# A change to a kernel

A Trainium2 kernel in raw Bass. Each change is traced through the code before it is run; then its result is given, and at the end why.

## The inputs

From the reference program:

~~~python
kernel_name = 'mk_seq_postln_d1_jaxref_r4_0c1eed'
~~~

The reference program's inputs, by name, type and shape:

~~~text
L0_attn_x: float32 [2, 2048, 256]
L0_attn_Wd: float32 [256, 256]
L0_attn_bd: float32 [256]
L0_attn_Wi: float32 [256, 256]
L0_attn_bi: float32 [256]
L0_attn_gamma: float32 [256]
L0_attn_beta: float32 [256]
L0_ffn_Wg: float32 [8, 256]
L0_ffn_routing_bias: float32 [8]
L0_ffn_W1: float32 [8, 682, 256]
L0_ffn_W2: float32 [8, 682, 256]
L0_ffn_W3: float32 [8, 256, 682]
L0_ffn_Ws1: float32 [682, 256]
L0_ffn_Ws2: float32 [682, 256]
L0_ffn_Ws3: float32 [256, 682]
~~~

## The kernel

This version passes the check below. Parts that the changes do not touch are left out, as marked.

~~~python
from contextlib import ExitStack
import numpy as np
import concourse.bass as bass
from concourse import mybir
P = 128
ALU = mybir.AluOpType
ACT = mybir.ActivationFunctionType
F32 = mybir.dt.float32
F16 = mybir.dt.float16
U32 = mybir.dt.uint32
AX_X = mybir.AxisListType.X
I32 = mybir.dt.int32
# ... lines 13 to 15 left out
TB = 256
JB = TB // P
# ... lines 18 to 33 left out
def build(nc, xT, x_tok, small, wpack, out):
# ... lines 35 to 40 left out
    FC, REM, KD = dims(H, D)
    NC = FC + 1
# ... lines 43 to 46 left out
    NS = N // TB
# ... lines 48 to 53 left out
    DW = NC * D
    HVS = 4
    SLOTS = 3
# ... lines 57 to 74 left out
    assert HVS == 4 and NC == 6
# ... lines 76 to 84 left out
    with ctx:
        def sb(name, shape, dt):
            return ctx.enter_context(nc.sbuf_tensor(name, shape, dt))
        def sem(name):
            return ctx.enter_context(nc.semaphore(name))
# ... lines 90 to 161 left out
        xb = ([sb(f"xb{n}", [P, 2 * KD, TB], F16) for n in range(2)]
              + [sb(f"xb_odd{n}", [P, 2 * KD, TB], F16) for n in range(2)]
              + [sb(f"xb_tail{n}", [P, 2 * KD, TL], F16) for n in range(2)])
        sil = sb("sil", [P, SLOTS, TL], F32)
        g32 = sb("g32", [P, SLOTS, TL], F32)
        g_hi = sb("g_hi", [P, NC, TL], F16)
# ... lines 168 to 180 left out
        psC = ctx.enter_context(nc.psum_tensor("psC", [P, 2, 512], F32))
# ... lines 182 to 196 left out
        table_loaded = sem("table_loaded")
        dve_steps = sem("dve_steps")
        u_filled = [sem(f"u_filled{b}") for b in range(B)]
        residual_ready = sem("residual_ready")
        half_beta_ready = sem("half_beta_ready")
        shared_high_ready = sem("shared_high_ready")
        shared_low_ready = sem("shared_low_ready")
        states_ready = sem("states_ready")
        states_turned = sem("states_turned")
        states_read = sem("states_read")
        moments1_ready = sem("moments1_ready")
        moments2_ready = sem("moments2_ready")
        rstd1_ready = sem("rstd1_ready")
        rstd2_ready = sem("rstd2_ready")
        first_normed = sem("first_normed")
        y_ready = sem("y_ready")
        y_high_ready = sem("y_high_ready")
        y_low_ready = sem("y_low_ready")
        sums_ready = sem("sums_ready")
        centring_steps = sem("centring_steps")
        turned_weights_ready = sem("turned_weights_ready")
        beta_summed = sem("beta_summed")
        beta_part_ready = sem("beta_part_ready")
        parts_summed = sem("parts_summed")
        parts_copied = sem("parts_copied")
        parts_turned = sem("parts_turned")
        parts_ready = sem("parts_ready")
        gate_steps = sem("gate_steps")
        logits_ready = sem("logits_ready")
        largest_ready = sem("largest_ready")
        shifted_ready = sem("shifted_ready")
        weigh_steps = sem("weigh_steps")
        sums_of_exps_ready = sem("sums_of_exps_ready")
        inverses_ready = sem("inverses_ready")
        exps_ready = sem("exps_ready")
        early_steps = sem("early_steps")
        route_steps = sem("route_steps")
        mask_ready = sem("mask_ready")
        ranks_ready = sem("ranks_ready")
        blocks_ready = sem("blocks_ready")
        places_ready = sem("places_ready")
        pad_places_ready = sem("pad_places_ready")
        payload_ready = sem("payload_ready")
        scattered = [[sem(f"scattered{k}_{i}") for i in range(FLIGHT if k == 0 else 2)] for k in range(K)]
        pads_written = [sem(f"pads_written{e}") for e in range(E)]
        weight_set_ready = sem("weight_set_ready")
        first_high_ready = sem("first_high_ready")
        first_low_ready = sem("first_low_ready")
        rows_marked = sem("rows_marked")
        sets_free = sem("sets_free")
        xb_loaded = sem("xb_loaded")
        row_weights_loaded = sem("row_weights_loaded")
        spare_filled = sem("spare_filled")
        up_ready = sem("up_ready")
        silu_ready = sem("silu_ready")
        gated_ready = sem("gated_ready")
        gated_high_ready = sem("gated_high_ready")
        high_doubled = sem("high_doubled")
        gated_low_ready = sem("gated_low_ready")
        down_ready = sem("down_ready")
        down_read = sem("down_read")
        rows_stored = sem("rows_stored")
        rows_gathered = [sem(f"rows_gathered{q}") for q in range(GS)]
        lot_ready = sem("lot_ready")
        norm_steps = sem("norm_steps")
        groups_normed = sem("groups_normed")
        last_normed = sem("last_normed")
        pool_moments_ready = sem("pool_moments_ready")
        pool_lot_steps = sem("pool_lot_steps")
        pool_lot_ready = sem("pool_lot_ready")
        out_stored = sem("out_stored")
        def two_groups(rows):
            return rows.rearrange("p j d -> p d j")
        def pair_stats(stats, q):
            return stats[:, JB * q:JB * (q + 1), :].rearrange("p j c -> p (j c)")
        def chunk_bank(c, T):
            return c % HVS if T <= TB else 2 * (c % 2)
        def second_product(c, T):
            bank = chunk_bank(c, T)
            return psA[:, bank, TB:TB + T] if T <= TB else psA[:, bank + 1, 0:T]
# ... lines 277 to 284 stand in the diff
        beta = sm[:, OB:OB + D]
        rb = sm[:, OR:OR + E]
        bd = sm[:, OC:OC + 2]
        bi = sm[:, OC + 2:OC + 4]
        wg = sm[:, OGW:OGW + KD * E]
        gamma_cols = sm[:, OGC:OGC + KD]
        beta_cols = sm[:, OGC + KD:OGC + 2 * KD]
        HALF = 2 * KD * P
        wdi = sm[:, OW:SM].rearrange("p (m w k e) -> p m w k e", m=KD, w=2, k=KD)
        NCONST = 15
        WARM = 10
        steps = range(NSTEP)
        MP = MW // 4
        pieces = [(a * MP, MP) for a in range(4)] + [(MW, DW // 2), (MW + DW // 2, DW // 2)]
        UP_PIECES = 4
        def parts_of(w, a, m):
            return [(wa[w][:, i, a:a + m] if a < MW else w3[w][:, i, a - MW:a - MW + m]) for i in range(2)]
        def whole(a, m):
            return m if a + m < MW + DW else m - D
        LOW_ORDER = [*range(0, NSTEP, B), *range(1, NSTEP, B)]
        def low_rank(s):
            return LOW_ORDER.index(s) + 1
        def step_of(n):
            return B * (n % (NT // B) // JT) + n // (NT // B)
        def tok(s):
            return (s % B) * (N // B) + s // B * TT
        def counted(eng, sem_, value):
            eng.wait_ge(sem_, value)
            eng.sem_inc(passed, 1)
        def one_row(ap, t):
            return ap[:, bass.ds(t, 1), :].rearrange("p a d -> p (a d)")
        def one(ap, t):
            return ap[:, bass.ds(t, 1), :].rearrange("p a d -> p (a d)")
        moves_rows = (nc.sync, nc.scalar)
        def expert_row(eng, e):
            word = eng.value_load(blocks[0:1, bass.ds(e, 1)], min_val=1, max_val=(NG + 1) * FIELD ** 2 - 1)
            groups = eng.snap(word & (FIELD - 1), min_val=1, max_val=NT)
            first = eng.snap((word >> FIELD_BITS) & (FIELD - 1), min_val=0, max_val=NR)
            group = eng.snap(word >> (2 * FIELD_BITS), min_val=0, max_val=NG) if eng in moves_rows else None
            return eng.snap(groups >> 1), eng.snap(groups & 1), first, group
        def pair_rows(eng, p):
            if eng in moves_rows:
                return [expert_row(eng, 2 * p + w) for w in range(2)]
            word = eng.value_load(pairs[0:1, bass.ds(p, 1)], min_val=1, max_val=(NT + 1) * FIELD ** 2 - 1)
            first = eng.snap(word & (FIELD - 1), min_val=0, max_val=NR)
            n = [eng.snap((word >> FIELD_BITS) & (FIELD - 1), min_val=1, max_val=NT),
                 eng.snap(word >> (2 * FIELD_BITS), min_val=1, max_val=NT)]
            return [(eng.snap(n[0] >> 1), eng.snap(n[0] & 1), first, None),
                    (eng.snap(n[1] >> 1), eng.snap(n[1] & 1), eng.snap(first + ((n[0] + 1) >> 1)), None)]
        def early_slot(i):
            return 4 + (SA - i) % 2
        def late_slot(i):
            return (i - S1) % 2
        def expert_blocks(eng, w, row, run):
            full, odd, first, group = row
            turns = eng.snap((full + 1) >> 1)
            def rows_from(n):
                return None if group is None else group + JB * n
            with eng.If(full > 0):
                with eng.Fori(0, turns) as i:
                    run(TB, first + 2 * i, rows_from(2 * i), 2 * w)
                    left = eng.snap(full - 2 * i)
                    with eng.If(left > 1):
                        run(TB, first + (2 * i + 1), rows_from(2 * i + 1), 2 * w + 1)
            with eng.If(odd > 0):
                run(TL, eng.snap(first + full), None if group is None else eng.snap(group + JB * full), 4 + w)
        def blocks_until(eng, e):
            full, odd, first, _ = expert_row(eng, e)
            return eng.snap(eng.snap(first + full) + odd)
        FINISH = [[S1 + q for q in OWN[i]] + list(range(sum(EXTRA[:i]), sum(EXTRA[:i + 1]))) for i in range(S2)]
        LOTS = [i for i in range(S2) if FINISH[i]]
        POOL_LOT = len(LOTS) - 2
        ORDER = []
        for i in range(S2):
            ORDER += [q for q in dict.fromkeys([S1 + i] + FINISH[i]) if q not in ORDER]
        assert sorted(ORDER) == list(range(NS))
        def experts(eng, run, first=None):
            with eng.Fori(0, E // 2) as p:
                pair = pair_rows(eng, p)
                for w in range(2):
                    if first:
# ... lines 366 to 368 left out
        def _(sp):
# ... lines 370 to 379 left out
            def room_for(b):
                if not isinstance(b, int):
                    counted(sp, xb_loaded, LOADS * b)
                    counted(sp, up_ready, NC * (b - 1))
# ... lines 384 to 386 left out
                if b > 1:
                    sp.wait_ge(up_ready, NC * (b - 1))
# ... lines 389 to 456 left out
        def _(pool):
# ... lines 458 to 481 left out
            pool.sem_inc(gated_low_ready, SLOTS)
# ... lines 483 to 495 left out
            def rstd2(s):
                b = s % B
                pool.wait_ge(moments2_ready, s + 1)
                if s >= B:
                    pool.wait_ge(y_ready, s - B + 1)
                pool.wait_ge(rstd1_ready, s + 1)
                t.add(pool.tensor_scalar(ve[:, :], stat2[b][:, :, 2], 1.0 / D, LN_EPS / 4.0, ALU.mult, ALU.add))
                t.add(pool.tensor_scalar(nm2[:, :], stat2[b][:, :, 1], -1.0, 1.0, ALU.mult, ALU.mult))
                t.wait()
                t.add(pool.tensor_tensor(rs2[b][:, :], ve[:, :], neg_half[:, 0:JT], ALU.pow))
                t.wait()
                pool.tensor_tensor(nb2[b][:, :], nm2[:, :], rs2[b][:, :], ALU.mult).then_inc(rstd2_ready, 1)
            def logits(s):
                b, g0 = s % B, tok(s) // P
                scaled, summed, normed_ = (gate_parts[:, n, :, :] for n in range(3))
                pool.wait_ge(parts_ready, s + 1)
                pool.wait_ge(rstd2_ready, s + 1)
                g = gate_tally
                g.add(pool.tensor_tensor(scaled, parts[:, b, :, E:2 * E],
                                         rs1[b][:, :].unsqueeze(2).to_broadcast([P, JT, E]), ALU.mult))
                g.wait()
                g.add(pool.tensor_tensor(summed, scaled, parts[:, b, :, 0:E], ALU.add))
                g.wait()
                g.add(pool.tensor_tensor(normed_, summed, rs2[b][:, :].unsqueeze(2).to_broadcast([P, JT, E]),
                                         ALU.mult))
                g.wait()
                pool.tensor_tensor(gate[:, g0:g0 + JT, :], normed_, rb.unsqueeze(1).to_broadcast([P, JT, E]),
                                   ALU.add).then_inc(logits_ready, 1)
            gate_tally = Tally(pool, gate_steps)
            def add_x(s):
                b = s % B
                pool.wait_ge(u_filled[b], 16 * (s // B))
                pool.dma_start(u[b], x_tok[tok(s):tok(s) + TT, :].rearrange("(j p) d -> p j d", p=P),
                               accum_op=ALU.add).then_inc(x_loaded[b], 16)
            def add_beta(s):
                pool.wait_ge(first_x_loaded[s], 16)
                pool.tensor_tensor(u[s], u[s], half_beta[:, :].unsqueeze(1).to_broadcast([P, JT, D]), ALU.add)\
                    .then_inc(residual_ready, 1)
            def fetch(n):
                pool.dma_start(stage[:, :], wpack[n]).then_inc(weights_loaded, 16)
            def high_part(t, w, a, m):
                t.add(pool.tensor_scalar(parts_of(w, a, m)[0], stage[:, a:a + m], WS, 1.0, ALU.mult, ALU.mult))
                t.add(pool.tensor_scalar(stage[:, a:a + m], stage[:, a:a + m], WS, 1.0, ALU.mult, ALU.mult))
            def low_part(t, w, a, m):
                hi, lo = parts_of(w, a, m)
                full = whole(a, m)
                t.add(pool.tensor_tensor(lo[:, 0:full], stage[:, a:a + full], hi[:, 0:full], ALU.subtract))
                if full < m:
                    t.add(pool.tensor_scalar(stage[:, a + full:a + m], stage[:, a + full:a + m], low_row[:, 0:1], 1.0,
                                             ALU.mult, ALU.mult))
                    t.add(pool.tensor_scalar(lo[:, full:m], hi[:, full:m], low_sign[:, 0:1], 1.0,
                                             ALU.mult, ALU.mult))
                    t.wait()
                    t.add(pool.tensor_tensor(lo[:, full:m], stage[:, a + full:a + m], lo[:, full:m], ALU.subtract))
            pool.tensor_scalar(half_beta[:, :], beta, 0.5, 1.0, ALU.mult, ALU.mult).then_inc(half_beta_ready, 1)
            pool.wait_ge(half_beta_ready, 1)
            pool.wait_ge(states_ready, 1)
            add_beta(0)
            pool.wait_ge(states_ready, 2)
            add_beta(1)
            pool.wait_ge(xT_loaded[B], 16)
            fetch(0)
            for s in steps:
                rstd1(s)
                if B <= s + 1 < NSTEP:
                    add_x(s + 1)
                if s:
                    logits(s - 1)
                rstd2(s)
                if s == NSTEP - 1:
                    logits(s)
                if s == len(pieces):
                    pool.wait_ge(shared_low_ready, len(pieces) + len(MIXED))
                    fetch(1)
            def shift():
                pool.wait_ge(largest_ready, 1)
                pool.tensor_tensor(ex[:, :, :], gate[:, :, :], top[:, :, 0:1].to_broadcast([P, NT, E]), ALU.subtract)\
                    .then_inc(shifted_ready, 1)
            def weigh():
                t = Tally(pool, weigh_steps)
# ... lines 576 to 581 stand in the diff
                t.wait()
                t.add(pool.tensor_tensor(twos_w, fours_w[:, :, 0:2], fours_w[:, :, 2:4], ALU.add))
                t.wait()
                pool.tensor_tensor(es[:, :].unsqueeze(2), twos_w[:, :, 0:1], twos_w[:, :, 1:2], ALU.add)\
                    .then_inc(sums_of_exps_ready, 1)
                t.add(pool.tensor_scalar(ex[:, :, :], ex[:, :, :], 1.0 / WS, 1.0, ALU.mult, ALU.mult))
                t.wait()
                pool.wait_ge(inverses_ready, 1)
                pool.tensor_tensor(y_weights, ex[:, :, :], es[:, :].unsqueeze(2).to_broadcast([P, NT, E]), ALU.mult)\
                    .then_inc(payload_ready, 1)
            def convert_step(t, n, w, i):
                a, m = pieces[i // 2]
                if i == 0:
                    pool.wait_ge(weights_loaded, 16 * n + 16)
                if i % 2 == 0:
                    high_part(t, w, a, m)
                else:
                    t.wait()
                    low_part(t, w, a, m)
                if i == 2 * len(pieces) - 1:
                    t.wait()
                    pool.sem_inc(weight_set_ready, 1)
            def conversion(n):
                return Tally(pool, convert_steps, 3 * len(pieces) + 3, n - 2)
            def convert(n, w):
                t = conversion(n)
                for i in range(2 * len(pieces)):
                    convert_step(t, n, w, i)
            pool.wait_ge(products_ready, 4 * NSTEP)
            pool.wait_ge(states_turned, 2 * NSTEP)
            pool.wait_ge(first_normed, NSTEP)
            pool.sem_inc(sets_free, 1)
            pool.wait_ge(rows_marked, 8)
            shift()
            weigh()
            pool.wait_ge(places_ready, 1)
            pool.wait_ge(payload_ready, 1)
            pool.wait_ge(spare_filled, 16)
            def pad_rows(e):
                for j in range(JB):
                    pool.indirect_dma_start(
                        out=xs, out_offset=bass.IndirectOffsetOnAxis(ap=pad_at[:, e, j:j + 1], axis=0),
                        in_=zeros[:, :], in_offset=None, bounds_check=NG * P - 1, oob_is_err=False)\
                        .then_inc(pads_written[e], 16)
            def scatter_first(beside):
                for n in range(NT):
                    if n % JT == 0:
                        pool.wait_ge(y_low_ready, low_rank(B * (n % (NT // B) // JT) + n // (NT // B)))
                    if n >= FLIGHT:
                        pool.wait_ge(scattered[0][n % FLIGHT], 16 * (n // FLIGHT))
                    pool.indirect_dma_start(
                        out=xs, out_offset=bass.IndirectOffsetOnAxis(ap=place[:, 0, n:n + 1], axis=0),
                        in_=y_rows[:, n, :], in_offset=None).then_inc(scattered[0][n % FLIGHT], 16)
                    beside(n)
            def scatter(k, flight, beside=None):
                for n in range(NT):
                    if n >= flight:
                        landed = n - flight
                        pool.wait_ge(scattered[k][landed % 2], 16 * (landed // 2 + 1))
                    pool.indirect_dma_start(
                        out=xs, out_offset=bass.IndirectOffsetOnAxis(ap=place[:, k, n:n + 1], axis=0),
                        in_=y_rows[:, n, :], in_offset=None).then_inc(scattered[k][n % 2], 16)
                    if beside:
                        beside(n)
            def convert_beside(e, first, fetched):
                t = conversion(e + 1)
                def step(n):
                    if n == first and e >= 2:
                        counted(pool, down_ready, blocks_until(pool, e - 2) + SA)
                    if 0 <= n - first < 2 * len(pieces):
                        convert_step(t, e + 1, e % 2, n - first)
                    if n == fetched:
                        fetch(e + 2)
                return step
            second = convert_beside(1, 20, NT - 1)
            def second_beside(n):
                if n == 17:
                    pool.wait_ge(first_low_ready, len(pieces) + len(MIXED))
                    fetch(2)
                second(n)
# ... lines 662 to 721 left out
        def _(act):
# ... lines 723 to 754 left out
            def copy_sums(s):
# ... lines 756 to 758 left out
                act.activation(part_rows[:, :], psC[:, 0, P * (s % B):P * (s % B + 1)], ACT.Identity,
                               bias=beta_part[:, 0:1]).then_inc(parts_copied, 1)
            def copy_parts(s):
# ... lines 762 to 764 left out
                act.activation(parts[:, s % B, :, :],
                               psC[:, 1, P * (s % B):P * (s % B + 1)]
# ... lines 767 to 773 left out
            def chunk_steps(g, T):
                def silu(c):
                    act.wait_ge(up_ready, NC * g + c + 1)
                    act.wait_ge(gated_ready, NC * g + c + 1 - SLOTS + HVS)
                    n = P if c < FC else R2
                    r0 = 0 if c < FC else R2
                    act.activation(sil[r0:r0 + n, c % SLOTS, 0:T], psA[0:n, chunk_bank(c, T), 0:T], ACT.Silu,
                                   scale=1.0 / (XS * WS)).then_inc(silu_ready, 1)
                def high(c):
                    act.wait_ge(gated_ready, NC * g + c + 1 + HVS)
                    n = P if c < FC else R2
                    act.activation(g_hi[0:n, c, 0:T], gated_rows(g, c, 0, n, T), ACT.Copy).then_inc(gated_high_ready, 1)
                    if c == FC:
                        act.wait_ge(gated_high_ready, NC * g + c + 1)
# ... lines 788 to 793 left out
            act.activation(beta_part[:, 0:1], psC[:, 1, 3 * P:3 * P + 1], ACT.Copy).then_inc(beta_part_ready, 1)
# ... lines 795 to 825 left out
            def ffn_block(g, T=TB, beside=None):
                silu, high = chunk_steps(g, T)
                silu(0)
                for c in range(1, NC):
# ... lines 830 to 833 left out
                high(NC - 1)
# ... lines 835 to 856 left out
            def first_high_beside(g):
                def step(c):
                    if g == 2 and c == 1:
                        first_high(0)
                    elif g in (3, 4) and c in (1, 3):
                        first_high(2 * g - 5 + c // 2)
                    elif g == 5 and c == 1:
# ... lines 864 to 874 left out
            def norm_groups(lot, part):
                if part == 0 and lot >= POOL_LOT:
                    act.wait_ge(pool_lot_ready, lot - POOL_LOT + 1)
                elif part == 0:
# ... lines 879 to 886 left out
            def store(lot):
# ... lines 888 to 892 left out
                for run in [[q for q in pairs if q >= S1], [q for q in pairs if q < S1]]:
                    if run:
                        q, m = run[0], len(run)
                        act.dma_start(out[q * TB:(q + m) * TB, :].rearrange("(j p) d -> p j d", p=P),
# ... lines 897 to 911 left out
        def _(pe):
# ... lines 913 to 950 left out
            def weight_sums(n):
                if n:
                    pe.wait_ge(centring_steps, KD + 1)
                for k in range(KD):
                    rhs = centred[:, k * E:(k + 1) * E] if n else wg[:, k * E:(k + 1) * E]
                    last = pe.matmul(psC[:, 1, 2 * P + n * E:2 * P + (n + 1) * E], ones32[:, :], rhs,
                                     start=(k == 0), stop=(k == KD - 1))
                last.then_inc(sums_ready, 1)
            def beta_sum():
                pe.wait_ge(turned_weights_ready, 1)
                for k in range(KD):
                    for j in range(JT):
                        last = pe.matmul(psC[Q * j:Q * (j + 1), 1, 3 * P:3 * P + 1], turned_weights[:, 0, k, :],
                                         half_beta_cols[:, k:k + 1], start=(k == 0), stop=(k == KD - 1))
                last.then_inc(beta_summed, 1)
            def gate_sums(s):
# ... lines 967 to 969 left out
                for n, src in enumerate((xt[s % XT], st[b])):
                    for k in range(KD):
                        for j in range(JT):
                            last = pe.matmul(psC[Q * j:Q * (j + 1), 0, P * b:P * (b + 1)],
# ... lines 974 to 976 left out
            def turn_parts(s):
# ... lines 978 to 980 left out
                pe.transpose(psC[:, 1, P * (s % B):P * (s % B + 1)], part_rows[:, :], ident[:, :])\
                    .then_inc(parts_turned, 1)
            def ranks():
                pe.wait_ge(mask_ready, 1)
                m = mask_h[:, :, :].rearrange("p t e -> p (t e)")
                pe.matmul(psC[:, 1, 0:NT * E], tri[:, :], m, start=True, stop=True)
                pe.matmul(psC[:, 1, NT * E:2 * NT * E], ones[:, :], m, start=True, stop=True).then_inc(ranks_ready, 1)
            def up(w, g, chunks, T=TB, slot=0, beside=None):
# ... lines 989 to 996 left out
                for c in chunks:
                    if T <= TB:
                        before = c - 4 if c >= 4 else (c + 4 if c + 4 < NC else c) - NC
                    else:
                        before = c - 2 if c >= 2 else (-1 if c == 0 else TAIL_BANK - NC)
                    pe.wait_ge(gated_ready, NC * g + before + 1 + HVS)
                    if c == (TAIL_BANK if T <= TB else TAIL_BANK // 2):
# ... lines 1004 to 1010 left out
            def down(w, g, T=TB):
                W3 = w3[w][:, :, :].rearrange("p s (c d) -> p s c d", d=D)
                for c in range(NC):
                    pe.wait_ge(gated_low_ready, NC * g + c + 1 + SLOTS)
# ... lines 1015 to 1025 left out
            def ffn_block(w, g, T=TB, slot=0, between=None, beside=None):
                up(w, g, range(NC), T, slot, beside)
# ... lines 1028 to 1041 left out
            def read_first(word, c):
# ... lines 1043 to 1046 left out
                elif c == 1:
                    nc.regs_alu(first, word, FIELD - 1, ALU.bitwise_and)
                    nc.regs_alu(first, first, SA, ALU.add)
                elif c == 2:
                    nc.regs_alu(odd, n, 1, ALU.bitwise_and)
                    nc.regs_alu(past, n, 1, ALU.logical_shift_right)
                elif c == 3:
                    nc.regs_alu(past, past, first, ALU.add)
            def read_second(word, c):
# ... lines 1056 to 1059 left out
                elif c == 1:
                    nc.regs_alu(odd, n, 1, ALU.bitwise_and)
                    nc.regs_alu(past, n, 1, ALU.logical_shift_right)
                elif c == 2:
                    nc.regs_alu(past, past, first, ALU.add)
            def expert_turns(w, beside):
                with pe.If_lt(first_of[w][pe.engine], past_of[w][pe.engine]):
                    first = pe.snap(first_of[w], donate=True, min_val=SA, max_val=SA + NR)
                    past = pe.snap(past_of[w], donate=True, min_val=SA, max_val=SA + NR)
                    with pe.Fori(first, past, 2) as g:
                        ffn_block(w, g, TB, 2 * w, beside=beside)
                        odd = pe.snap(g + 1)
                        with pe.If(odd < past):
                            ffn_block(w, odd, TB, 2 * w + 1, beside=beside)
# ... lines 1074 to 1077 left out
            for _ in range(WARM - 1):
                pe.matmul(psC[:, 0, :], ones[:, :], zeros[:, 0:D].bitcast(F16), start=True, stop=True)
# ... lines 1080 to 1121 left out
            assert E // 2 <= NC
# ... lines 1123 to 1138 left out
        def _(dve):
# ... lines 1140 to 1207 left out
            def shared_low(i):
# ... lines 1209 to 1214 left out
                if full < m:
                    dve.wait_ge(shared_low_ready, i + 1)
                    for r, end in MIXED:
                        dve.tensor_copy(lo[r:end, full:m], hi[r:end, full:m]).then_inc(shared_low_ready, 1)
            def centre_first():
                dve.wait_ge(sums_ready, 1)
                for k in range(KD):
                    c.add(dve.scalar_tensor_tensor(turned_weights[:, 0, k, 0:E], psC[:, 1, 2 * P:2 * P + E], -1.0 / D,
# ... lines 1223 to 1228 left out
            def centre_second():
# ... lines 1230 to 1232 left out
                for k in range(KD):
                    ins = dve.scalar_tensor_tensor(turned_weights[:, 1, k, E:2 * E], psC[:, 1, 2 * P + E:2 * P + 2 * E],
# ... lines 1235 to 1267 left out
            def inverses():
                dve.wait_ge(sums_of_exps_ready, 1)
                dve.reciprocal(es[:, :], es[:, :]).then_inc(inverses_ready, 1)
            def count():
                dve.wait_ge(mask_ready, 1)
                dve.wait_ge(ranks_ready, 1)
                t.add(dve.tensor_copy(tot[:, :, :], psC[:, 1, NT * E:2 * NT * E].rearrange("p (t e) -> p e t", e=E)))
                t.wait()
                t.add(dve.tensor_tensor_scan(inc[:, :, :].rearrange(flat), seg[:, :, :].rearrange(flat),
                                             tot[:, :, :].rearrange(flat), 0.0, ALU.mult, ALU.add))
                t.wait()
                t.add(dve.tensor_scalar(cnt_i[:, 0, :], inc[:, :, NT - 1], 1.0, P - 1.0, ALU.mult, ALU.add))
                t.wait()
                t.add(dve.tensor_single_scalar(cnt_i[:, 1, :], cnt_i[:, 0, :], P.bit_length() - 1,
                                               ALU.logical_shift_right))
                t.wait()
                t.add(dve.tensor_scalar(ngroup, cnt_i[:, 1, :], float(JB), None, ALU.max))
                t.wait()
                t.add(dve.tensor_tensor_scan(upto, one8[:, :], ngroup, 0.0, ALU.mult, ALU.add))
                t.wait()
                t.add(dve.tensor_tensor(start, upto, ngroup, ALU.subtract))
                t.add(dve.tensor_tensor(inc[:, :, :], tot[:, :, :], inc[:, :, :], ALU.subtract))
                t.wait()
            def block_counts():
                t.add(dve.tensor_copy(cnt_i[:, 2, :], ngroup))
                t.wait()
                t.add(dve.tensor_single_scalar(cnt_i[:, 1, :], cnt_i[:, 2, :], 1, ALU.logical_shift_right))
                t.wait()
                t.add(dve.tensor_copy(nblock, cnt_i[:, 1, :]))
                t.wait()
                t.add(dve.scalar_tensor_tensor(turns, nblock, 2.0 * JB, ngroup, ALU.mult, ALU.subtract))
                t.add(dve.tensor_tensor_scan(b_upto, one8[:, :], nblock, 0.0, ALU.mult, ALU.add))
                t.wait()
                t.add(dve.tensor_tensor(b_upto, b_upto, nblock, ALU.subtract))
            def block_words():
                t.wait()
                both = turns.rearrange("p (q w) -> p q w", w=2)
                t.add(dve.scalar_tensor_tensor(pair_n[:, :], both[:, :, 1], float(FIELD), both[:, :, 0],
                                               ALU.mult, ALU.add))
                t.add(dve.scalar_tensor_tensor(nblock, start, float(FIELD), b_upto, ALU.mult, ALU.add))
                t.wait()
                t.add(dve.scalar_tensor_tensor(pairs[:, :], pair_n[:, :], float(FIELD),
                                               b_upto.rearrange("p (q w) -> p q w", w=2)[:, :, 0],
                                               ALU.mult, ALU.add))
                t.wait()
                dve.scalar_tensor_tensor(blocks[:, :], nblock, float(FIELD), turns, ALU.mult, ALU.add)\
                    .then_inc(blocks_ready, 1)
            def place_keys():
                t.add(dve.scalar_tensor_tensor(inc[:, :, :], start.unsqueeze(2).to_broadcast([P, E, NT]), -float(P),
                                               inc[:, :, :], ALU.mult, ALU.add))
                t.wait()
                t.add(dve.tensor_tensor(key[:, :, :], inc[:, :, :].rearrange("p e t -> p t e"),
                                        psC[:, 1, 0:NT * E].rearrange("p (t e) -> p t e", e=E), ALU.subtract))
                t.wait()
                t.add(dve.scalar_tensor_tensor(key[:, :, :], key[:, :, :], BIG, mask_h[:, :, :], ALU.add, ALU.mult))
                t.wait()
            def largest_keys(lo, hi):
                for n in range(lo, hi):
                    ins = dve.max(top[:, n, :], key[:, n, :])
                t.add(ins)
            def places():
                t.wait()
                dve.tensor_scalar(place[:, :, :], top[:, :, 0:K].rearrange("p t k -> p k t"), -1.0, BIG,
                                  ALU.mult, ALU.add).then_inc(places_ready, 1)
            def pads():
                t.add(dve.scalar_tensor_tensor(tail, start, float(P), cnt_i[:, 0, :], ALU.mult, ALU.add))
                t.add(dve.tensor_scalar(limit, upto, float(P), None, ALU.mult))
                t.wait()
                t.add(dve.scalar_tensor_tensor(pad[:, :, :], tail.unsqueeze(2).to_broadcast([P, E, JB]), 1.0 - P,
                                               iota_r[:, :].unsqueeze(1).to_broadcast([P, E, JB]), ALU.add, ALU.add))
                t.wait()
                t.add(dve.tensor_tensor(past_limit[:, :, :], pad[:, :, :],
                                        limit.unsqueeze(2).to_broadcast([P, E, JB]), ALU.is_ge))
                t.wait()
                dve.scalar_tensor_tensor(pad_at[:, :, :], past_limit[:, :, :], BIG, pad[:, :, :], ALU.mult, ALU.add)\
                    .then_inc(pad_places_ready, 1)
            def first_low(i):
                a, m = pieces[i]
                hi, lo = parts_of(0, a, m)
                dve.wait_ge(first_high_ready, i + 1)
                if i == 0:
                    dve.wait_ge(sets_free, 1)
                full = whole(a, m)
                dve.scalar_tensor_tensor(lo, stage[:, a:a + m], WS, hi, ALU.mult, ALU.subtract)\
                    .then_inc(first_low_ready, 1)
                if full < m:
                    dve.wait_ge(first_low_ready, i + 1)
                    for r, end in MIXED:
# ... lines 1356 to 1362 stand in the diff
                    dve.scalar_tensor_tensor(gated_rows(g, c, 0, n, T), src, 1.0 / (XS * WS),
                                             sil[r0:r0 + n, c % SLOTS, 0:T], ALU.mult, ALU.mult).then_inc(gated_ready, 1)
                def low(c):
                    dve.wait_ge(gated_high_ready, NC * g + c + 1)
                    if c < FC:
                        rows = [(g_lo[:, c, 0:T], 0, P)]
                    else:
                        rows = [(g_hi[R2:R2 + Q, c, 0:T], 0, Q), (g_hi[Q:REM, c, 0:T], Q, REM)]
                    for dst, r, end in rows:
                        last = dve.tensor_tensor(dst, gated_rows(g, c, r, end, T), g_hi[r:end, c, 0:T], ALU.subtract)
                    last.then_inc(gated_low_ready, 1)
                return gated, low
            def ffn_block(g, T=TB, beside=None):
                gated, low = chunk_steps(g, T)
                for c in range(NC):
                    gated(c)
                    if beside:
                        beside(c)
                    if c:
                        low(c - 1)
                low(NC - 1)
                if beside:
                    beside(NC)
            gated_first, low_first = chunk_steps(0, TL)
            def add_shared(g, tiles):
                dve.wait_ge(down_ready, g + 1)
                for j, n in enumerate(tiles):
                    ins = dve.scalar_tensor_tensor(one(y, n), down_sum(j), 1.0 / WS, one(y, n), ALU.mult, ALU.add)
                ins.then_inc(down_read, 1)
            t = Tally(dve, dve_steps)
            dve.wait_ge(wdi_loaded[0], 16)
            centre_first()
            centre_second()
            dve.wait_ge(consts_ready, NCONST)
            for s, m in ((0, 0), (0, 1), (1, 0)):
                scan(s, m)
            dve.wait_ge(small_loaded, 16)
            for s in steps:
                first_norm(s)
                if s - 1 in (0, 2):
                    low_rows(s - 1)
                if s + 2 < NSTEP:
                    scan(s + 2, 0)
                if 1 <= s <= len(pieces):
                    shared_low(s - 1)
                if s == EARLY:
                    gated_first(0)
                    gated_first(1)
            t = Tally(dve, route_steps)
            def routed_beside(g):
                def step(c):
                    if g == 1 and c == 0:
                        mark_chosen()
                    elif g == 1 and c in (1, 2):
# ... lines 1417 to 1430 stand in the diff
                        first_low(0)
                    elif g == 3 and c < 2:
                        low_half(6, c)
                    elif g == 3 and c < 4:
                        low_half(1, c - 2)
                    elif g == 3 and c == 4:
                        block_words()
                    elif g == 3 and c == NC:
                        low_half(3, 0)
                        low_half(3, 1)
                    elif g == 4 and c < 2:
                        low_half(5, c)
                    elif g == 4 and c < 4:
                        low_half(7, c - 2)
                    elif g == 4 and c == 4:
                        pads()
                    elif g == 5 and c < 4:
                        first_low(1 + c)
                    elif g == 5 and c == NC:
                        first_low(5)
                return step
            def ahead_tiles(g):
                return range(JL * g, JL * (g + 1))
            low_first(1)
            gated_first(3)
            low_first(2)
            gated_first(4)
            largest_early()
            low_first(3)
            gated_first(5)
            low_first(4)
            low_first(5)
            largest_late()
            ties()
            add_shared(0, ahead_tiles(0))
            ffn_block(1, TL, beside=routed_beside(1))
            add_shared(1, ahead_tiles(1))
            for g in range(2, SA):
                ffn_block(g, TL, beside=routed_beside(g))
                add_shared(g, ahead_tiles(g))
            dve.wait_ge(blocks_ready, 1)
            experts(dve, lambda w, T, b, group, slot: ffn_block(b + SA, T))
            r = blocks_until(dve, E - 1)
            t = Tally(dve, norm_steps)
            def moments(lot, pairs, part=0, parts=2 * JT):
                if part == 0 and lot > 1:
                    dve.wait_ge(groups_normed, JB * sum(len(FINISH[i]) for i in LOTS[:lot - 1]))
                for n, q in list(enumerate(pairs))[part:part + parts]:
                    ins = dve.bn_stats(pair_stats(nstat[lot % 2], n), two_groups(y[:, q * JB:(q + 1) * JB, :]))
                return ins
            def inverse(lot, pairs):
                groups = [y[:, q * JB + j, :] for q in pairs for j in range(JB)]
                m = len(groups)
                nstat_, nv_, nr_, na_, nb_ = (n[lot % 2] for n in (nstat, nv, nr, na, nb))
                t.wait()
                v, r_, a, mean = nv_[:, 0:m], nr_[:, 0:m], na_[:, 0:m], nstat_[:, 0:m, 1]
                t.add(dve.tensor_scalar(v, nstat_[:, 0:m, 2], 1.0 / D, LN_EPS, ALU.mult, ALU.add))
                t.wait()
                t.add(dve.tensor_single_scalar(a.bitcast(I32), v.bitcast(I32), 1, ALU.logical_shift_right))
                t.wait()
                t.add(dve.tensor_scalar(r_.bitcast(I32), a.bitcast(I32), -1.0, float(0x5f3759df), ALU.mult, ALU.add))
                for _ in range(3):
                    t.wait()
                    t.add(dve.tensor_tensor(a, r_, r_, ALU.mult))
                    t.wait()
                    t.add(dve.scalar_tensor_tensor(a, a, -0.5, v, ALU.mult, ALU.mult))
                    t.wait()
                    t.add(dve.scalar_tensor_tensor(r_, a, 1.5, r_, ALU.add, ALU.mult))
                t.wait()
                dve.scalar_tensor_tensor(nb_[:, 0:m], mean, -1.0, r_, ALU.mult, ALU.mult).then_inc(lot_ready, 1)
            def last_groups(lot, pairs):
                groups = [y[:, q * JB + j, :] for q in pairs for j in range(JB)]
                m = len(groups)
                dve.wait_ge(pool_lot_ready, 2)
                for j in range(m // 2, m):
                    dve.tensor_scalar(groups[j], groups[j], nr[lot % 2][:, j:j + 1], nb[lot % 2][:, j:j + 1],
                                      ALU.mult, ALU.add).then_inc(last_normed, 1)
            def gathered(q):
                for m in range((K - 1) * NT + JB * q, (K - 1) * NT + JB * (q + 1)):
                    dve.wait_ge(rows_gathered[m % GS], 16 * (m // GS + 1))
# ... lines 1511 to 1532 left out
def pack(a):
    x = np.asarray(a["L0_attn_x"])
    B, T, D = x.shape
# ... lines 1536 to 1552 left out
    FC, REM, KD = dims(H, D)
# ... lines 1554 to 1580 left out
~~~

## The check

Each version is built for the chip and then run in the instruction-level simulator with its race detector on. The run must end, and the outputs must be finite and agree with the reference within bounds. A version can fail by a data race, a semaphore race, a deadlock, NaN or inf, wrong values, a read of memory that it has not written, or a refusal by the build. The simulator fills memory that was never written with NaN and refuses most reads of bytes that still belong to an earlier tile. The race detector takes semaphore waits and drains, with what follows from them, as order. Queue order serves between TensorE's matmuls and transposes, except in the row-tile case below; on another engine it does not order a compute instruction's write after an earlier compute instruction's read, whatever the distance. It also counts as data races, when nothing orders them, two engines on one PSUM bank and 32-partition quadrant, reads included; two matmuls from different row tiles of one tiling mode into one bank and quadrant; and two Pool instructions in which different Q7 cores both read or both write the same 16 partitions, the cores being counted from each operand's start partition. A wait on an engine's compute instruction covers its earlier compute instructions. Most reads of SBUF or PSUM bytes last written under another tensor's name are refused, padding included.

## Change 1, to the kernel above

~~~diff
--- before.py
+++ after.py
@@ -277,8 +277,10 @@
         def down_sum(j):
             return psB[:, j, 0:D] if j < JB else psA[:, TAIL_BANK, 0:D]
         def gated_rows(g, c, r, end, T):
-            if isinstance(g, int) and g < 2 or c % SLOTS == 0:
+            if isinstance(g, int) and g < 2 or c % SLOTS == 0 and T > TB:
                 return g32[r:end, c % SLOTS, 0:T]
+            if c % SLOTS == 0:
+                return psC[r:end, 0, TB:TB + T]
             return psC[r:end, c % SLOTS - 1, 0:T]
         block = ctx.enter_context(nc.Block())
         gamma = sm[:, OG:OG + D]
@@ -576,6 +578,7 @@
                 pool.wait_ge(exps_ready, 1)
                 pool.wait_ge(mask_ready, 1)
                 pool.wait_ge(y_ready, NSTEP - 1)
+                pool.wait_ge(gated_low_ready, 2 * NC + SLOTS)
                 t.add(pool.tensor_tensor(ex[:, :, :], ex[:, :, :], mask_h[:, :, :], ALU.mult))
                 t.wait()
                 t.add(pool.tensor_tensor(fours_w, ex[:, :, 0:K], ex[:, :, K:E], ALU.add))
@@ -1356,7 +1359,7 @@
                         dve.tensor_copy(lo[r:end, full:m], hi[r:end, full:m]).then_inc(first_low_ready, 1)
             def chunk_steps(g, T):
                 def gated(c):
-                    dve.wait_ge(gated_low_ready, NC * g + c + 1)
+                    dve.wait_ge(gated_low_ready, NC * g + c + 1 + (1 if c == 0 and T <= TB else 0))
                     dve.wait_ge(silu_ready, NC * g + c + 1)
                     r0, n = (0, P) if c < FC else (R2, R2)
                     src = second_product(c, T) if c < FC else psA[R2:P, chunk_bank(c, T), 0:T]
@@ -1417,14 +1420,14 @@
                         low_half(4, c - 1)
                     elif g == 1 and c == 3:
                         count()
-                    elif g == 1 and c == 4:
+                    elif g == 1 and c == NC:
                         place_keys()
-                    elif g == 1 and c == NC - 1:
                         largest_keys(0, NT // 2)
-                    elif g == 1 and c == NC:
-                        inverses()
+                    elif g == 2 and c == 0:
                         largest_keys(NT // 2, NT)
                         places()
+                    elif g == 2 and c == 1:
+                        inverses()
                     elif g == 2 and c == 4:
                         block_counts()
                     elif g == 2 and c == NC:
~~~

### Trace

1. The hunks, in order.
- `gated_rows`: slot 0 (`c % SLOTS == 0`, so c = 0 and 3) with `T <= TB` moves from `g32` to `psC[r:end, 0, TB:TB + T]`, the upper half of bank 0.
- `weigh` on Pool: new `pool.wait_ge(gated_low_ready, 2 * NC + SLOTS)`, value 15.
- DVE `gated`: the wait on `gated_low_ready` rises by 1 for `c == 0 and T <= TB`.
- `routed_beside`: `place_keys` and the first `largest_keys` go to g=1, c=NC; the second `largest_keys` and `places` to g=2, c=0; `inverses` to g=2, c=1.

2. New placement. Precedence gives `(int and g < 2) or (slot 0 and T > TB)`. The blocks run with `TL` have a tail bank and `JL` tiles, so TL > TB appears to hold; its definition is left out. They keep `g32`. Expert blocks with T = 256 now map: c=0 bank 0 columns 256:512, c=1 bank 0 columns 0:256, c=2 bank 1, c=3 bank 0 upper, c=4 bank 0 lower, c=5 bank 1. The range ends at 512 fp32, inside `psC` `[P, 2, 512]`. DVE writes it as F32, ACT reads it; `gated` for c=0 reads `second_product` from `psA` and `sil` from SBUF, one PSUM input. `low` reads one PSUM input. Operands are legal, and `gated(c)` writes the bytes before any read.

3. Who touches bank 0 in such a block? DVE: `gated(c)` writes, `low(c)` reads. ACT: `high(c)` reads `gated_rows(g, c, 0, n, T)` after `act.wait_ge(gated_ready, NC * g + c + 1 + HVS)`, which is the count of `gated(c)` itself. DVE order in `ffn_block`: gated0, gated1, low0, gated2, low1, gated3, low2, gated4, low3, gated5, low4, low5.

4. Meaning of the wait in `gated`. `gated_low_ready` starts at `SLOTS` = 3, and `low(c)` of block g brings it to 6g + c + 4. A wait for 6g + c + 1 therefore means `low(c - 3)` is complete. With the extra 1, `gated(0)` waits for 6g + 2, which is `low(4)` of block g-1. That `low` waited on `gated_high_ready` for `high(4)`, so the last ACT reader of bank 0 in the previous block is ordered before `gated(0)`. This pair is closed, and the value is reached earlier on the same queue, so no hang.

5. Is `gated(1)` ordered against `high(0)`? Take g = 10. `gated(0)` writes bank 0 columns 256:512 and raises `gated_ready`; `high(0)` may then read them on all 128 partitions. `gated(1)` writes bank 0 columns 0:256, 128 partitions. Its waits: `gated_low_ready` >= 62, `low(4)` of block 9, already met; `silu_ready` >= 62, `silu(1)`. It is issued before `low(0)`, the first DVE wait on `gated_high_ready` for `high(0)`. The only possible order is through ACT: a wait on `silu(1)` covers `high(0)` only if `high(0)` is issued earlier. The ACT block shows `silu(0)`, a loop over `range(1, NC)`, then `high(NC - 1)`; the loop body is left out.

6. Both orders of that body are tested. If `silu(c)` precedes `high(c - 1)`, `gated(1)` and `high(0)` run unordered on bank 0. The same holds for c=3,4: `high(3)` reads the upper half while `gated(4)` waits only for `low(1)` and `silu(4)`. If `high(c - 1)` precedes `silu(c)`, those two pairs close. Next pair: `high(1)` against `gated(3)`; `low(1)` precedes `gated(3)` on DVE and waits for `high(1)`, closed. `high(1)` reading while `low(0)` reads bank 0: `high(1)` waits for `gated(1)` only, `low(0)` waits for `high(0)` only, and `low(0)` is issued after `gated(1)`. ACT issues `high(1)` without any printed wait on `gated_low_ready`. So ACT reads columns 0:256 while DVE reads 256:512 of the same bank, whichever order the loop body has. The Trainium skill, "PSUM — Partial Sum Buffer", states that two engines on one bank and quadrant collide, read against read and at disjoint columns included; the check counts this as a race. `high(4)` against `low(3)` repeats it.

7. Routing moves. Pool waits for 15 = `low(5)` of block 1 (6 + 5 + 4), reached without `inverses`; `inverses` at g=2, c=1 then waits on `sums_of_exps_ready`, which Pool can now supply, no cycle. `place_keys` still reads `psC` bank 1 in block 1, before `gated(2)` of block 2 writes it on DVE; `t.wait()` in `place_keys` orders them. `count`, `place_keys`, `largest_keys`, `places` keep their order; `shift` reads `top` before `exps_ready`, and its ordering against `largest_keys` rests on unchanged or omitted lines.

8. Forecast. Steps 4 and 7 close. Step 6 leaves ACT and DVE unordered on `psC` bank 0 in every block with T = TB, first `gated(1)` against `high(0)` or else `low(0)` against `high(1)`. It should be reported as a data race at the first full expert block, before any value comparison.

Verdict before the run: it fails with a data race (chance of passing: 6 in 100).

### Result

The version failed with a data race.

~~~text
PsumBankConflict: PSUM bank conflict (core 0): DVE WRITE(psC) and the earlier Activation READ(psC) both use PSUM bank 6, partitions 0-31, and nothing orders them: the earlier instruction is Activation instruction #186 and engine DVE is only synchronized with Activation instructions through #185.
Prior Instruction I-4470 : ACT Activation wait:S[gated_ready]>=R[Activation_tmp_4467] out=[dt.float16@g_hi_set:[[2304, 128], [1, 256]]] in=[dt.float32@psC_set+256:[[1024, 128], [1, 256]], 0, 1, 0] func=ActivationFunctionType.Copy  update:S[gated_high_ready]++1
Current Instruction I-11303 : DVE TensorScalarPtr wait:S[silu_ready]>=R[DVE_tmp_11294] out=[dt.float32@psC_set:[[1024, 128], [1, 256]]] in=[dt.float32@psA_set+768:[[2048, 128], [1, 256]], 0.0009765625, dt.float32@sil_set+384:[[1152, 128], [1, 256]]] op0=AluOpType.mult reverse0=False op1=AluOpType.mult reverse1=False apply_transpose=False is_tensor_scalar_addr=False is_scalar_tensor_tensor=True is_tensor_tensor_scan=False negate_second_output=False  update:S[gated_ready]++1
~~~

## Trying a fix

Step 6 found this: its first branch is the reported pair. Activation #186, reading `psC_set+256`, is `high(0)`; the DVE write of `psC_set` is `gated(1)`, whose `silu_ready` wait covers only #185. Alternating banks by chunk also parts `low(0)` from `high(1)`, which one wait in `gated(1)` would not.

~~~diff
--- before.py
+++ after.py
@@ -280,6 +280,6 @@
             if isinstance(g, int) and g < 2 or c % SLOTS == 0 and T > TB:
                 return g32[r:end, c % SLOTS, 0:T]
-            if c % SLOTS == 0:
-                return psC[r:end, 0, TB:TB + T]
+            if T <= TB:
+                return psC[r:end, c % 2, TB * (c // 2 % 2):TB * (c // 2 % 2) + T]
             return psC[r:end, c % SLOTS - 1, 0:T]
         block = ctx.enter_context(nc.Block())
@@ -1360,5 +1360,5 @@
             def chunk_steps(g, T):
                 def gated(c):
-                    dve.wait_ge(gated_low_ready, NC * g + c + 1 + (1 if c == 0 and T <= TB else 0))
+                    dve.wait_ge(gated_low_ready, NC * g + c + 1 + (1 if c < 2 and T <= TB else 0))
                     dve.wait_ge(silu_ready, NC * g + c + 1)
                     r0, n = (0, P) if c < FC else (R2, R2)
~~~

`high(c)` now shares no bank with `gated(c + 1)` or `low(c - 1)`, and `low(c)` precedes `gated(c + 2)` on DVE. Bytes recur after four chunks, behind a wait for `low(c - 3)`. Across blocks, `gated(1)` reuses chunk 5's bytes and needs 6g + 3, which the widened term gives; that count is raised earlier on DVE, so no deadlock follows. Left-out readers of `psC` and faults in later blocks remain the risk. Chance of passing: 88 in 100.

The patched version passed the check.

The passing run bears out the bank split and the wait widened to `c < 2` together; neither hunk was run alone and the patched version was not run on a chip. The patch cures the fault: slot 0 stays in `psC` for T <= TB, and the routing hunks stay. With T <= TB, `gated(1)` now waits for `low(5)` of the previous block. Blocks with T > TB keep their placement.

## Why change 1 failed

The rule comes from the Trainium skill, "PSUM — Partial Sum Buffer": two engines must not use one bank and quadrant at once, even at disjoint columns. By that page the fault shows on a chip too where the two accesses overlap in time: the run completes with status 1004 and the reader mostly gets wrong data, while a write that collides only with a read, as here, landed intact (not run). Before the change, c = 0 and 3 lived in `g32`, so consecutive chunks never shared a bank.

The trace in hindsight. Steps 5 and 6 decided it, and both hold: step 5 named `gated(1)` against `high(0)` on bank 0, the reported pair. It rested on the left-out ACT loop body; the message settles that `silu(1)` does not cover `high(0)`, the first branch of step 6.

Step 2 guessed TL > TB; the strides 2304 = 6 × 384 and 1152 = 3 × 384 give TL = 384. Step 7 left `shift` against `largest_keys` to omitted lines; the patched version, with the same routing, passed. The failing run stopped before the pair `high(1)` against `low(0)`; in the patched version these use banks 1 and 0.

To carry over. When a pipeline slot is moved into the spare columns of a PSUM bank that another slot uses, list every TensorE, ACT and DVE access to that bank and quadrant, reads included, and find the wait or drain, or what follows from them, that orders each cross-engine pair, within a block as well as across blocks.
